# A change to a kernel

A Trainium2 kernel in raw Bass for eight cores. Each change is traced through the code before it is run; then its result is given, and at the end why.

## The inputs

The reference program's inputs, by name, type and shape, before any split over the cores:

~~~text
L0_attn_x: float32 [4, 2048, 2048]
L0_attn_wq: float32 [2048, 2048]
L0_attn_bq: float32 [2048]
L0_attn_wk: float32 [2048, 2048]
L0_attn_bk: float32 [2048]
L0_attn_wv: float32 [2048, 2048]
L0_attn_bv: float32 [2048]
L0_attn_gq: float32 [2048]
L0_attn_gk: float32 [2048]
L0_attn_w_mix: float32 [1, 5]
L0_attn_wo: float32 [2048, 2048]
L0_attn_bo: float32 [2048]
L0_ffn_w1: float32 [5632, 2048]
L0_ffn_w2: float32 [5632, 2048]
L0_ffn_w3: float32 [2048, 5632]
~~~

## The kernel

This version passes the check below. Parts that the changes do not touch are left out, as marked.

~~~python
import math
import numpy as np
import ml_dtypes
import concourse.bass as bass
import concourse.mybir as mybir
from concourse.bass_utils import run_bass_kernel_spmd
from contextlib import ExitStack
F32 = mybir.dt.float32
BF16 = mybir.dt.bfloat16
AX = mybir.AxisListType
ALU = mybir.AluOpType
ACT = mybir.ActivationFunctionType
L = 2048
DM = 2048
H = 16
HD = 128
HID = 5632
MYT = 1024
SCALE = float(HD) ** (-0.5)
EPS_RMS = 1e-6
EPS_LN = 1e-5
EPS_FFN = 1e-8
CH_SHIFTS = [0, 1, 2, 4, 8]
def compute_seq_shifts(num_shifts, max_len=2048):
# ... lines 25 to 30 left out
    else:
        positive = sorted(set((max(1, round(math.exp(math.log(max_s) * i / (half - 1)))) for i in range(half))))
        while len(positive) < half:
            new_vals = []
            for i in range(len(positive) - 1):
                mid = (positive[i] + positive[i + 1]) // 2
                if mid not in positive and mid not in new_vals:
                    new_vals.append(mid)
                if len(positive) + len(new_vals) >= half:
                    break
            if not new_vals:
                v = positive[-1] + 1
                while len(positive) + len(new_vals) < half and v <= max_s:
                    new_vals.append(v)
                    v += 1
# ... lines 46 to 51 left out
SEQ_SHIFTS = compute_seq_shifts(16, 2048)
NS = len(SEQ_SHIFTS)
DUP = 48
NW = DUP + 256
NST = 4
RW = 22
PARTS = [(0, 1), (2, 3)]
def key_groups():
    use = {}
    for si, s in enumerate(SEQ_SHIFTS):
        for t in range(8):
            use.setdefault(((t - s) // 8, (t - s) % 8), []).append((si, t))
    out = []
    for o in sorted({o for o, _ in use}):
# ... lines 66 to 75 left out
GROUPS = key_groups()
NG = len(GROUPS)
OFFS = sorted({g[0] for g in GROUPS})
def row_of(o):
    r = DUP + (o if o >= -DUP else o + 256)
    assert 0 <= r and r + 128 <= NW
    return r
STRIPS = ([("K", st, tuple(range(16)), 1) for st in range(4)]
# ... lines 84 to 89 left out
NSTRIP = len(STRIPS)
CB = [0]
for _s in STRIPS:
    CB.append(CB[-1] + len(_s[2]))
NU = 8 * NSTRIP
NQ0 = 160
NL0 = NU - 32
LASTP = len(PARTS) - 1
US_MM = 0.216
def unit(u):
    return STRIPS[u // 8] + (u % 8,)
S_OF = {(s[0], s[1], s[3]): i for i, s in enumerate(STRIPS)}
DV_N, AC_N, SQ_N = {}, {}, {}
# ... lines 103 to 110 left out
NKQ = len(SQ_N)
# ... lines 112 to 122 left out
            at = u0 - 7 + tb if tb <= 5 else u0 + tb - 6
            for q in range(4):
                per.setdefault(at, []).append(("X", half, tb, q))
    for S in range(1, NSTRIP):
        fu = 8 * S
        for i in range(len(STRIPS[S][2])):
            if S <= 20:
                at = fu - 7 + i if i < 6 else fu - 1
            else:
                at = fu - 8 + i
            per.setdefault(at, []).append(("W", S, i))
    out = []
    for at in sorted(per):
        for pc in per[at]:
            out.append(pc + (at,) if pc[0] == "X" else pc + (0, at))
    return out
FEED = feed_table()
NF = len(FEED)
W_IDX = {(p[1], p[2]): k for k, p in enumerate(FEED) if p[0] == "W"}
X_IDX = {}
for _k, _p in enumerate(FEED):
    if _p[0] == "X":
        X_IDX.setdefault((_p[1], _p[2], _p[3]), []).append(_k)
C_SC = 1.1
C_AV = 1.1
PAIRS = [(gi, bi, si, t) for gi, g in enumerate(GROUPS) for bi, prs in enumerate(g[2]) for (si, t) in prs]
NP = len(PAIRS)
GP = [0]
for _g in GROUPS:
    GP.append(GP[-1] + sum(len(x) for x in _g[2]))
RUNS = []
GR = [0]
for _gi, _g in enumerate(GROUPS):
    for _si in range(NS):
        _bt = [(bi, t) for bi, prs in enumerate(_g[2]) for (si, t) in prs if si == _si]
        for _i in range(0, len(_bt), 2):
            _b = _bt[_i:_i + 2]
            assert all(x[1] - x[0] == _b[0][1] - _b[0][0] for x in _b)
            assert len(_b) == 1 or _b[1][0] == _b[0][0] + 1
            RUNS.append((_gi, _b[0][0], _si, _b[0][1], len(_b)))
    GR.append(len(RUNS))
NR = len(RUNS)
assert sum(r[4] for r in RUNS) == NP
BG = ([("sc", st, i, C_SC * RUNS[i][4] + 0.3) for st in range(4) for i in range(NR)]
      + [("rmix", 0, 0, 6.0)]
      + [("sma", st, 0, 3.0) for st in range(4)] + [("smb", st, 0, 2.5) for st in range(4)]
      + [("av", st, i, C_AV) for st in range(4) for i in range(NP)])
S_SSQ = 8 * (S_OF[("Q", 3, 0)] + 1) + 1
def make_plan():
    slots = []
    pos = 0
    debt = 0.0
    nu = 0
    trq = []
    tr_slot = {}
    prev_cost = 0.0
    need = [[(st, tb) for st in PARTS[p] for tb in range(8)] for p in range(len(PARTS))]
    while nu < NU:
        v = len(slots)
        u = None
        if nu < NQ0:
            u = nu
        else:
            p = (nu - NQ0) // 32
            if all(k in tr_slot for k in need[p]):
                u = nu
        tr = []
        done_bg = pos >= len(BG)
        while trq and v >= NQ0 - 8 + trq[0][1] and len(tr) < ((8 if done_bg else 2) if u is None else 1):
            tr.append(trq.pop(0))
        for k in tr:
            tr_slot[k] = v
        if u is None:
            T = 4.0
            nf = 0
        else:
            T = len(STRIPS[u // 8][2]) * 3 * US_MM
            nf = sum(1 for f in FEED if f[4] == u)
        avail = T - prev_cost - 0.8 * nf + debt
        a = pos
        while pos < len(BG) and avail > 0:
            kind, st, i, c = BG[pos]
            if kind == "sc" and v < 8 * S_OF[("Q", st, 0)] + 9:
                break
            if kind == "rmix" and v < S_SSQ + 8:
                break
            if kind == "av" and (v < 137 + 8 * st or (st >= 2 and (st - 2, 7) not in tr_slot)
                                 or (st >= 2 and tr_slot[(st - 2, 7)] >= v)):
                break
            avail -= c
            pos += 1
            if kind == "av" and i == NP - 1:
                trq += [(st, tb) for tb in range(8)]
        debt = min(avail, 0.0)
        slots.append({"u": u, "bg": (a, pos), "tr": tr})
        prev_cost = 0.8 * len(tr)
        if u is not None:
            k = STRIPS[u // 8][0]
            prev_cost += {"K": 0.9, "Q": 6.0, "V": 0.0}.get(k, 2.4 if u >= NL0 else 0.0)
            nu += 1
    assert pos == len(BG) and not trq
    return slots
PLAN = make_plan()
NSLOT = len(PLAN)
SLOT_OF = {s["u"]: v for v, s in enumerate(PLAN) if s["u"] is not None}
SM_SLOT = {}
for _v, _s in enumerate(PLAN):
    for _i in range(*_s["bg"]):
        if BG[_i][0] == "sma":
            SM_SLOT[BG[_i][1]] = _v
TR_N = {}
for _s in PLAN:
    for _k in _s["tr"]:
        TR_N[_k] = len(TR_N)
NTR0 = len(TR_N)
GT = 528
GAM = {}
_g = 0
for _v in range(2, NSLOT - 34):
    for _i in range(0 if PLAN[_v]["u"] is not None and _v < 160 and _v % 8 == 7 else 3):
        if _g < GT:
            GAM.setdefault(_v, []).append(_g)
            _g += 1
assert _g == GT
S_GAM = max(max(GAM), SM_SLOT[3]) + 1
TR_BEFORE = sum(len(_s["tr"]) for _s in PLAN[:S_GAM])
FW = [(w, 0, h) for w in (0, 1) for h in (0, 1)]
for _c in range(44):
    if _c + 1 < 44:
        FW += [(w, _c + 1, h) for w in (0, 1) for h in (0, 1)]
    if _c >= 1:
        FW += [(2, _c - 1, h) for h in (0, 1)]
FW += [(2, 43, h) for h in (0, 1)]
FW_N = {f: i for i, f in enumerate(FW)}
GC = 4
def ap(t, off, dims, p0=0, np_=128):
    a = t.ap()
    return bass.AP(tensor=a.tensor, offset=a.offset + p0 * a.ap[0][0] + off,
                   ap=[[a.ap[0][0], np_]] + [list(d) for d in dims])
def dap(t_ap, off, dims):
    return bass.AP(tensor=t_ap.tensor, offset=off, ap=[list(d) for d in dims])
def build_nc(debug=False):
    nc = bass.Bass("TRN2", target_bir_lowering=False)
    ins = {}
    for nm, shp in [
        ("xT", [2, 8, 128, 2048]), ("xn", [8, 128, 2048]),
        ("wq", [4, 16, 128, 512]), ("wk", [4, 16, 128, 512]), ("wv", [4, 16, 128, 512]),
        ("wo", [4, 16, 128, 512]),
        ("bq", [DM]), ("bk", [DM]), ("bv", [DM]), ("bo", [DM]), ("gq", [DM]), ("gk", [DM]),
        ("wmix", [1, 5]), ("w1", [44, 128, 2048]), ("w2", [44, 128, 2048]), ("w3", [44, 128, 2048]),
        ("cid", [128, 128]), ("cones", [128, 128]),
    ]:
        ins[nm] = nc.dram_tensor(nm, shp, F32, kind="ExternalInput").ap()
    y_out = nc.dram_tensor("y", [8, 128, 2048], F32, kind="ExternalOutput").ap()
    k_h = nc.dram_tensor("k_h", [4, 8, NW, 512], F32).ap()
    v_h = nc.dram_tensor("v_h", [4, 8, NW, 512], F32).ap()
    rk_h = nc.dram_tensor("rk_h", [NW, 8], F32).ap()
    p_h = nc.dram_tensor("p_h", [4, 8, 128, 512], F32).ap()
    base = (nc._sbuf_addr_for_side("left") + 63) // 64 * 64
    top = nc._sbuf_addr_for_side("right")
    o = [base]
    def sb(name, cols, dt=F32, at=None):
        nb = cols * (2 if dt == BF16 else 4)
        if at is None:
            at = o[0]
            o[0] += (nb + 31) // 32 * 32
            assert o[0] <= top, name
        return nc.alloc_sbuf_tensor_at(name, [128, cols], dt, offset=at)
# ... lines 291 to 294 left out
    gacc = sb("gacc", GT)
    gcol = sb("gcol", 4)
    th = sb("th", 8)
    ssq = sb("ssq", 96)
    rr = sb("rr", 24)
# ... lines 300 to 311 left out
    acc = sb("acc", 16384)
    ab = [sb("ab0", 4096, at=o_acc), sb("ab1", 4096, at=o_acc + 49152)]
    kv = sb("kv", 6144, at=o_acc + 16384)
    cst = sb("cst", 2048, at=o_acc + 40960)
    o_w = o[0]
# ... lines 317 to 319 left out
    ev = sb("ev", 1024)
    pad = sb("pad", 544)
    o_sc = o[0]
    sc = sb("sc", 2048)
    gam = sb("gam", 1536)
    junk = sb("junk", 512)
    fw = sb("fw", 4096, at=o_sc)
    q12 = [sb("q12_%d" % i, 2048, BF16, at=o_w + 2048 * s) for i, s in enumerate((10, 12, 16, 18))]
    qa = sb("qa", 1024, BF16, at=o_w + 2048 * 14)
    sig = [sb("sig0", 512, at=o_w + 2048 * 15), pad]
    sth = [sb("sth%d" % i, 2048, BF16, at=o_w + 4096 * i) for i in range(5)]
    assert o_stg == o_w + RW * 2048
    q3 = [sb("q3_%d" % i, 2048, BF16, at=o_w + 2048 * 20 + 4096 * i) for i in range(4)]
    es = ExitStack()
    bank = [es.enter_context(nc.psum_tensor("bank%d" % i, [128, 512], F32))[:] for i in range(6)]
    pair = es.enter_context(nc.psum_tensor("pair", [128, 1024], F32))
    bank += [pair[:, 0:512], pair[:, 512:1024]]
    def sem(name):
        return es.enter_context(nc.semaphore(name))
    c_ld = sem("c_ld")
    stg_ld = [sem("stg_ld%d" % i) for i in range(4)]
    ac_hi = sem("ac_hi")
    dv_lo = sem("dv_lo")
    pe_u = sem("pe_u")
    pe_w = sem("pe_w")
    dv_ev = sem("dv_ev")
    ac_ev = sem("ac_ev")
    ac_sq = sem("ac_sq")
    dv_q = sem("dv_q")
    k_st = [[sem("k_st%d%d" % (st, b)) for b in range(2)] for st in range(4)]
    v_st = [[sem("v_st%d%d" % (st, b)) for b in range(2)] for st in range(4)]
    p_st = [sem("p_st%d" % b) for b in range(2)]
    cst_ld = [sem("cst_ld%d" % i) for i in range(4)]
    kv_ld = [sem("kv_ld%d" % i) for i in range(3)]
    dv_s = sem("dv_s")
    dv_p = sem("dv_p")
    gam_ld = [sem("gam_ld%d" % i) for i in range(3)]
    ac_g = sem("ac_g")
    dv_g = sem("dv_g")
    pe_g = sem("pe_g")
    dv_r = sem("dv_r")
    ac_r = sem("ac_r")
    rk_st = sem("rk_st")
    rk_ld = sem("rk_ld")
    dv_sm = sem("dv_sm")
    ac_ex = sem("ac_ex")
    dv_sb = sem("dv_sb")
    pe_tr = sem("pe_tr")
    ac_tr = sem("ac_tr")
    dv_tr = sem("dv_tr")
    p_ld = [sem("p_ld%d" % i) for i in range(4)]
    x_ld = [sem("x_ld%d" % i) for i in range(2)]
    bo_ld = sem("bo_ld")
    dv_xr = sem("dv_xr")
    dv_bo = sem("dv_bo")
    dv_ln = sem("dv_ln")
    ac_ln = sem("ac_ln")
    dv_x2 = sem("dv_x2")
    fw_ld = [sem("fw_ld%d" % i) for i in range(4)]
    dv_fq = sem("dv_fq")
    pe_g1 = sem("pe_g1")
    ac_sg = sem("ac_sg")
    dv_mu = sem("dv_mu")
# ... lines 383 to 390 left out
    def wait_unit(e, u):
        S, tb = u // 8, u % 8
        if tb < 7:
            e.wait_ge(pe_u, 7 * S + tb + 1)
        else:
            e.wait_ge(pe_w, CB[S + 1])
    def wait_evac(e, u):
        if u in DV_N:
            e.wait_ge(dv_ev, DV_N[u])
        else:
            e.wait_ge(ac_ev, AC_N[u])
    def ev_sem(u):
        kind, st, _, half, tb = unit(u)
        if kind == "K":
            return k_st[st][tb % 2], (32 * (tb // 2 + 1) if half == 1 else 128 + 16 * (tb // 2 + 1))
        if kind == "V":
            return v_st[st][tb % 2], (64 + 32 * (tb // 2 + 1) if half == 1 else 16 * (tb // 2 + 1))
        return p_st[tb % 2], 16 * ((u - NQ0) // 2 + 1)
    def wait_ev(e, u):
        if u < 2:
            return
        kind = unit(u - 2)[0]
        if kind != "Q":
            s, val = ev_sem(u - 2)
            e.wait_ge(s, val)
        if kind in ("K", "Q"):
            e.wait_ge(ac_sq, SQ_N[u - 2])
        if kind == "Q":
            e.wait_ge(dv_q, q_count(u - 2))
    def q_count(u):
        return 8 * unit(u)[1] + unit(u)[4] + 1
    def bank_of(u):
        return bank[u % 6]
    def xs_ap(tb, lo, j, n=1):
        return ap(xs, tb * 4096 + lo * 2048 + j * 128, [[1, 128 * n]])
    def w_ap(ci, lo):
        return ap(ws, (ci % RW) * 1024 + lo * 512, [[1, 512]])
    def acc_ap(ds, tb):
        return ap(acc, ds * 4096 + tb * 512, [[1, 512]])
    def feeds_of(u):
        return [k for k in range(NF) if FEED[k][4] == u]
    FEEDS = {u: [] for u in range(-1, NU)}
    for k in range(NF):
        FEEDS[FEED[k][4]].append(k)
    def piece_dst(k, lo):
        f = FEED[k]
        if f[0] == "W":
            return w_ap(CB[f[1]] + f[2], lo)
        return xs_ap(f[2], lo, 4 * f[3], 4)
    KV_CNT = {}
    kvn = [0, 0, 0]
    for kvi in range(8):
        for gi, g in enumerate(GROUPS):
            r = kvi * NG + gi
            kvn[r % 3] += 16
            KV_CNT[r] = kvn[r % 3]
    K_CST = {}
    Q_CST = {}
    BV_CST = {}
# ... lines 450 to 459 left out
    for st in range(4):
        cn[st] += 16
        BV_CST[st] = cn[st]
    RK_CNT = 16 * len(OFFS)
# ... lines 464 to 466 left out
    def _(e):
        st_ = {"lo": 0, "tr": 0}
        def need_piece(k):
            if k + 1 > st_["lo"]:
                e.wait_ge(dv_lo, k + 1)
                st_["lo"] = k + 1
        def proj(u):
            kind, st, js, half, tb = unit(u)
            S = u // 8
# ... lines 476 to 485 left out
            for i, j in enumerate(js):
                if tb == 0:
                    need_piece(W_IDX[(S, i)])
                if u < NQ0 and S in (0, 4, 16) and j % 4 == 0:
                    lst = X_IDX[(half, tb, j // 4)]
                    need_piece(lst[1] if S == 16 else lst[0])
# ... lines 492 to 499 left out
        def tr_ao(st, tb):
            n = TR_N[(st, tb)]
            if n == TR_BEFORE:
                e.wait_ge(dv_g, 2)
            elif n == 0:
                e.wait_ge(dv_s, 4 * NR)
            if tb == 0:
                e.wait_ge(dv_p, (st + 1) * NP)
            if n >= 2:
                e.wait_ge(dv_tr, n - 1)
            for h in range(4):
                m = e.transpose(bank[6 + n % 2][:, h * 128:(h + 1) * 128],
                                ap(ab[st % 2], tb * 512 + h * 128, [[1, 128]]), ident[:])
            m.then_inc(pe_tr, 1)
        def tr_x2(tb):
            e.wait_ge(dv_x2, tb + 1)
            for ds in range(4):
                n = NTR0 + 4 * tb + ds
                e.wait_ge(dv_tr, n - 1)
                for h in range(4):
                    m = e.transpose(bank[6 + n % 2][:, h * 128:(h + 1) * 128],
                                    ap(acc, ds * 4096 + tb * 512 + h * 128, [[1, 128]]), ident[:])
                m.then_inc(pe_tr, 1)
        XB = (2, 3)
        YB = (4, 5)
        def first(c, q):
            w, hf = q % 2, q // 2
            bk = bank[(YB if w else XB)[hf]]
            if c == 0:
                if w == 0:
# ... lines 530 to 535 left out
            for j in range(16):
                if hf == 0 and j % 8 == 0:
                    e.wait_ge(dv_fq, FW_N[(w, c, j // 8)] + 1)
                qw = ap(q12[(2 * c + w) % 4], j * 128, [[1, 128]])
# ... lines 540 to 545 left out
        def second(g):
            e.wait_ge(dv_fq, FW_N[(2, GC * g + GC - 1, 1)] + 1)
            for tb in range(8):
                if tb % 4 == 0:
                    e.wait_ge(dv_sl, 2 * (GC * g + GC - 1) + tb // 4 + 1)
                for ds in range(4):
                    n = g * 32 + tb * 4 + ds
                    bk = bank[G2[n % 4]]
                    if n >= 4:
                        e.wait_ge(dv_ad, n - 3)
# ... lines 556 to 565 left out
        e.wait_ge(c_ld, 48)
        for v in range(NSLOT + 2):
            u = PLAN[v]["u"] if v < NSLOT else None
            if u is not None:
                proj(u)
            if v == NSLOT:
                first(0, 0)
            if v == NSLOT + 1:
                first(0, 1)
            if v == S_GAM:
                e.wait_ge(dv_g, 1)
                if TR_BEFORE:
                    e.wait_ge(dv_tr, TR_BEFORE)
                e.matmul(bank[6][:, 0:3], ones[:], gcol[:, 0:3], start=True, stop=True).then_inc(pe_g, 1)
            if v < NSLOT:
                for st, tb in PLAN[v]["tr"]:
                    tr_ao(st, tb)
            tb = v - (NSLOT - 8) - 2
            if 0 <= tb < 8:
                tr_x2(tb)
        for c in range(44):
            for q in range(2 if c == 0 else 0, 4):
                first(c, q)
            if c % GC == 0 and c > 0:
                second(c // GC - 1)
        second(44 // GC - 1)
    @bl.vector
    def _(e):
        vs = {"p": 0}
        def self_p(val):
            if val > vs["p"]:
                e.wait_ge(dv_p, val)
                vs["p"] = val
        def evac(u):
            kind, st, js, half, tb = unit(u)
            bk = bank_of(u)
            eb = ap(ev, (u % 2) * 512, [[1, 512]])
            if kind == "K":
                wait_unit(e, u)
                wait_ev(e, u)
                t_, val = K_CST[u // 8]
                if tb == 0:
                    e.wait_ge(cst_ld[t_], val)
                e.tensor_tensor(eb, bk, ap(cst, t_ * 512, [[1, 512]]), ALU.add).then_inc(dv_ev, 1)
            elif kind == "Q":
                wait_unit(e, u)
                wait_ev(e, u)
                if tb == 0:
                    for t_ in (1, 2, 3):
                        e.wait_ge(cst_ld[t_], Q_CST[u // 8][t_])
                    if st >= 2:
                        e.wait_ge(dv_s, (st - 1) * NR)
                e.tensor_tensor(eb, bk, ap(cst, 512, [[1, 512]]), ALU.add).then_inc(dv_ev, 1)
                e.drain(fusable=True)
                e.tensor_tensor(ap(pad, 8, [[136, 4], [1, 128]]),
                                ap(ev, (u % 2) * 512, [[128, 4], [1, 128]]),
                                ap(cst, 1024, [[128, 4], [1, 128]]), ALU.mult)
                e.drain(fusable=True)
                e.tensor_copy(ap(pad, 0, [[136, 4], [1, 8]]), ap(pad, 128, [[136, 4], [1, 8]]))
                qm = ap(ab[st % 2], tb * 512, [[128, 4], [1, 128]])
                e.tensor_scalar(qm, ap(pad, 8, [[136, 4], [1, 128]]), wm[:, 0:1], None, ALU.mult)
                for ci in range(1, 5):
                    e.drain(fusable=True)
                    e.scalar_tensor_tensor(qm, ap(pad, 8 - CH_SHIFTS[ci], [[136, 4], [1, 128]]),
                                           wm[:, ci:ci + 1], qm, ALU.mult, ALU.add)
                e.drain(fusable=True)
                e.tensor_tensor(qm, qm, ap(cst, 1536, [[128, 4], [1, 128]]), ALU.mult).then_inc(dv_q, 1)
            elif u >= NL0:
                i = u - NL0
                ds = st
                wait_unit(e, u)
                if tb == 0:
                    e.wait_ge(p_ld[ds], 16)
                e.tensor_tensor(acc_ap(ds, tb), bk, acc_ap(ds, tb), ALU.add).then_inc(dv_ev, 1)
                e.wait_ge(x_ld[u % 2], 16 * (i // 2 + 1))
                e.drain(fusable=True)
                e.tensor_tensor(acc_ap(ds, tb), acc_ap(ds, tb), eb, ALU.add).then_inc(dv_xr, 1)
                if tb == 0:
                    e.wait_ge(bo_ld, 16 * (ds + 1))
                e.drain(fusable=True)
                e.tensor_tensor(acc_ap(ds, tb), acc_ap(ds, tb), pad[:, 0:512], ALU.add).then_inc(dv_bo, 1)
        def low(k):
            e.wait_ge(ac_hi, k + 1)
            e.tensor_tensor(piece_dst(k, 1), ap(stg, (k % 4) * 512, [[1, 512]]), piece_dst(k, 0),
                            ALU.subtract).then_inc(dv_lo, 1)
        def tr_low(n, tb, j0):
            e.wait_ge(ac_tr, n + 1)
            e.tensor_tensor(xs_ap(tb, 1, j0, 4), bank[6 + n % 2], xs_ap(tb, 0, j0, 4),
                            ALU.subtract).then_inc(dv_tr, 1)
        def kv_wait(kvi, gi):
            r = kvi * NG + gi
            e.wait_ge(kv_ld[r % 3], KV_CNT[r])
        def score(st, i):
            gi, b0, si, t0, n = RUNS[i]
            r = st * NG + gi
            if i == 0:
                e.wait_ge(dv_q, 8 * st + 8)
            if i == GR[gi]:
                kv_wait(st, gi)
            e.drain(fusable=True)
            e.tensor_tensor(pair[:, 0:512 * n], ap(ab[st % 2], t0 * 512, [[1, 512 * n]]),
                            ap(kv, (r % 3) * 2048 + b0 * 512, [[1, 512 * n]]), ALU.mult)
            e.drain(fusable=True)
            e.tensor_reduce(ap(sc, st * 512 + t0 * 64 + si, [[64, n], [16, 4]]),
                            ap(pair, 0, [[512, n], [128, 4], [1, 128]]), AX.X, ALU.add).then_inc(dv_s, 1)
        last_av = {}
        def attend(st, i):
            gi, bi, si, t = PAIRS[i]
            n = st * NP + i
            r = (4 + st) * NG + gi
            if i == 0:
                e.wait_ge(dv_sb, st + 1)
                e.wait_ge(cst_ld[st], BV_CST[st])
                if st >= 2:
                    e.wait_ge(pe_tr, max(TR_N[(st - 2, x)] for x in range(8)) + 1)
            if i == GP[gi]:
                kv_wait(4 + st, gi)
            fresh = (st, t) not in last_av
            if not fresh:
                self_p(last_av[(st, t)] + 1)
            last_av[(st, t)] = n
            for h in range(4):
                dst = ap(ab[st % 2], t * 512 + h * 128, [[1, 128]])
                m = e.scalar_tensor_tensor(
                    dst, ap(kv, (r % 3) * 2048 + bi * 512 + h * 128, [[1, 128]]),
                    ap(sc, st * 512 + (t * 4 + h) * 16 + si, [[1, 1]]),
                    ap(cst, st * 512 + h * 128, [[1, 128]]) if fresh else dst, ALU.mult, ALU.add)
            m.then_inc(dv_p, 1)
        def rmix():
            e.wait_ge(rk_ld, RK_CNT)
            e.wait_ge(ac_r, 1)
            e.tensor_scalar(rt[:, 0:8], rr[:, 16:24], SCALE, None, ALU.mult)
            e.drain(fusable=True)
            for si, s in enumerate(SEQ_SHIFTS):
                t0 = 0
                while t0 < 8:
                    of, tp = (t0 - s) // 8, (t0 - s) % 8
                    n = min(8 - t0, 8 - tp)
                    e.tensor_tensor(ap(rmat, t0 * 16 + si, [[16, n]]), rt[:, t0:t0 + n],
                                    ap(rkg, OFFS.index(of) * 8 + tp, [[1, n]]), ALU.mult)
                    t0 += n
        def soft_a(st):
            s3 = ap(sc, st * 512, [[64, 8], [16, 4], [1, 16]])
            e.drain(fusable=True)
            e.tensor_tensor(s3, s3, ap(rmat, 0, [[16, 8], [0, 4], [1, 16]]), ALU.mult)
            e.drain(fusable=True)
            s2 = ap(sc, st * 512, [[16, 32], [1, 16]])
            e.tensor_reduce(mx[:, 0:32], s2, AX.X, ALU.max)
            e.drain(fusable=True)
            e.tensor_tensor(s2, s2, ap(mx, 0, [[1, 32], [0, 16]]), ALU.subtract).then_inc(dv_sm, 1)
        def soft_b(st):
            s2 = ap(sc, st * 512, [[16, 32], [1, 16]])
            e.wait_ge(ac_ex, st + 1)
            e.drain(fusable=True)
            e.tensor_reduce(mx[:, 0:32], s2, AX.X, ALU.add)
            e.drain(fusable=True)
            e.reciprocal(mx[:, 0:32], mx[:, 0:32])
            e.drain(fusable=True)
            e.tensor_tensor(s2, s2, ap(mx, 0, [[1, 32], [0, 16]]), ALU.mult).then_inc(dv_sb, 1)
        def stats(tb, st_t, mv_t, rs_t, done):
            e.drain(fusable=True)
            for ds in range(4):
                e.bn_stats(st_t[:, tb * 24 + ds * 6: tb * 24 + ds * 6 + 6], acc_ap(ds, tb))
            e.drain(fusable=True)
            e.bn_aggr(mv_t[:, 2 * tb:2 * tb + 2], st_t[:, tb * 24:tb * 24 + 24])
            e.drain(fusable=True)
            e.tensor_scalar(rs_t[:, 2 * tb:2 * tb + 1], mv_t[:, 2 * tb + 1:2 * tb + 2], EPS_LN, None, ALU.add)
            e.drain(fusable=True)
            e.reciprocal(rs_t[:, 2 * tb:2 * tb + 1], rs_t[:, 2 * tb:2 * tb + 1]).then_inc(done, 1)
        def norm(tb, mv_t, rs_t, ready, done):
            e.wait_ge(ready, tb + 1)
            a4 = ap(acc, tb * 512, [[4096, 4], [1, 512]])
            e.drain(fusable=True)
            e.tensor_scalar(a4, a4, mv_t[:, 2 * tb:2 * tb + 1], rs_t[:, 2 * tb + 1:2 * tb + 2],
                            ALU.subtract, ALU.mult).then_inc(done, 1)
        def quant(f):
            w, c, h = FW[f]
            dst = ap((q12[(2 * c + w) % 4] if w < 2 else q3[c % 4]), h * 1024, [[1, 1024]])
            src = ap(fw, (f % 4) * 1024, [[1, 1024]])
            e.wait_ge(fw_ld[f % 4], 16 * (f // 4 + 1))
            if w < 2 and c >= 2:
                e.wait_ge(pe_g1, 4 * (c - 1))
            if w == 2 and c >= 4:
                e.wait_ge(pe_g2, 32 * (c // 4))
            if f == 0:
                e.wait_ge(pe_w, CB[NSTRIP - 2])
            if w == 0 and c == 1 and h == 0:
                e.wait_ge(pe_w, CB[NSTRIP])
            if w == 2 and c == 0 and h == 0:
                e.wait_ge(dv_xr, 32)
            e.drain(fusable=True)
            e.tensor_scalar(qa[:], src, th[:, 4 + w:5 + w], None, ALU.is_lt)
            e.drain(fusable=True)
            e.scalar_tensor_tensor(dst, src, th[:, w:w + 1], qa[:], ALU.is_gt, ALU.subtract).then_inc(dv_fq, 1)
        def gate(c, hf):
            e.wait_ge(ac_sg, 2 * c + hf + 1)
            e.wait_ge(pe_g1, 4 * c + 2 * hf + 2)
            e.tensor_tensor(sig[hf][:, 0:512], sig[hf][:, 0:512], bank[(4, 5)[hf]], ALU.mult).then_inc(dv_mu, 1)
        def hid_low(c, hf):
            e.wait_ge(ac_sh, 2 * c + hf + 1)
            e.tensor_tensor(ap(sth[c % 5], 1024 + hf * 512, [[1, 512]]), sig[hf][:, 0:512],
                            ap(sth[c % 5], hf * 512, [[1, 512]]), ALU.subtract).then_inc(dv_sl, 1)
        def add2(g, tb):
            for ds in range(4):
                n = g * 32 + tb * 4 + ds
                e.wait_ge(pe_g2, n + 1)
                if n >= 1:
                    e.wait_ge(dv_ad, n)
                e.tensor_tensor(acc_ap(ds, tb), bank[(0, 1, 6, 7)[n % 4]], acc_ap(ds, tb),
                                ALU.add).then_inc(dv_ad, 1)
        e.wait_ge(c_ld, 48)
        for k in FEEDS[-1]:
            low(k)
        for v in range(NSLOT + 3):
            pu = PLAN[v - 1]["u"] if 1 <= v <= NSLOT else None
            u = PLAN[v]["u"] if v < NSLOT else None
            if pu is not None:
                evac(pu)
            tb = v - (NSLOT - 8) - 2
            if 0 <= tb < 8:
                norm(tb, lnmv, lnrs, ac_ln, dv_x2)
            if 1 <= v <= NSLOT:
                for st, tb in PLAN[v - 1]["tr"]:
                    tr_low(TR_N[(st, tb)], tb, 4 * st)
            tb = v - (NSLOT - 8) - 3
            if 0 <= tb < 8:
                for ds in range(4):
                    tr_low(NTR0 + 4 * tb + ds, tb, 4 * ds)
            if u is not None:
                for k in FEEDS[u]:
                    low(k)
            tb = v - (NSLOT - 8) - 1
            if 0 <= tb < 8:
                stats(tb, lnst, lnmv, lnrs, dv_ln)
            if u is not None and NSLOT - 16 + 2 <= v < NSLOT - 16 + 6:
                quant(v - (NSLOT - 16 + 2))
            if v == S_SSQ:
                e.wait_ge(ac_sq, NKQ)
                e.tensor_reduce(rt[:, 0:24], ap(ssq, 0, [[4, 24], [1, 4]]), AX.X, ALU.add)
                e.drain(fusable=True)
                e.tensor_scalar(rt[:, 0:24], rt[:, 0:24], 1.0 / DM, EPS_RMS, ALU.mult, ALU.add)
                e.drain(fusable=True)
                e.reciprocal(rt[:, 0:24], rt[:, 0:24]).then_inc(dv_r, 1)
            if v == S_GAM:
                e.wait_ge(ac_g, GT)
                e.tensor_reduce(gcol[:, 0:3], ap(gacc, 0, [[176, 3], [1, 176]]), AX.X, ALU.add).then_inc(dv_g, 1)
            if v == S_GAM + 1:
                e.wait_ge(pe_g, 1)
                e.tensor_scalar(gcol[:, 0:3], bank[6][:, 0:3], 1.0 / (HID * DM), EPS_FFN, ALU.mult, ALU.add)
                e.drain(fusable=True)
                e.tensor_scalar(th[:, 0:3], gcol[:, 0:3], 0.5, None, ALU.mult)
                e.tensor_scalar(th[:, 4:7], gcol[:, 0:3], -0.5, None, ALU.mult).then_inc(dv_g, 1)
            if v < NSLOT:
                for b in range(*PLAN[v]["bg"]):
                    kind, st, i, _ = BG[b]
                    if kind == "sc":
                        score(st, i)
                    elif kind == "av":
                        attend(st, i)
                    elif kind == "rmix":
                        e.wait_ge(dv_s, 4 * NR)
                        rmix()
                    elif kind == "sma":
                        soft_a(st)
                    elif kind == "smb":
                        soft_b(st)
        for c in range(44):
            if c + 1 < 44:
                for w in (0, 1):
                    for h in (0, 1):
                        quant(FW_N[(w, c + 1, h)])
            gate(c, 0)
            if c >= 1:
                quant(FW_N[(2, c - 1, 0)])
            hid_low(c, 0)
            if c >= 1:
                quant(FW_N[(2, c - 1, 1)])
            gate(c, 1)
            hid_low(c, 1)
            if c % GC == 0 and c > 0:
                for tb in range(8):
                    add2(c // GC - 1, tb)
# ... lines 848 to 856 left out
    def _(e):
        def unit_work(u):
# ... lines 859 to 861 left out
            if kind in ("K", "Q"):
                e.wait_ge(dv_ev, DV_N[u])
                col = ((64 + tb * 4 + st) if kind == "Q" else (half * 32 + tb * 4 + st))
                if kind == "K":
                    e.dma_start(out=dap(k_h, ((st * 8 + tb) * NW + DUP + half * 128) * 512, [[512, 128], [1, 512]]),
                                in_=eb).then_inc(k_st[st][tb % 2], 16)
                    if half == 1:
                        e.dma_start(out=dap(k_h, (st * 8 + tb) * NW * 512, [[512, DUP], [1, 512]]),
                                    in_=ap(ev, (u % 2) * 512, [[1, 512]], 128 - DUP, DUP)).then_inc(k_st[st][tb % 2], 16)
                e.drain(fusable=True)
                e.activation(junk[:], eb, ACT.Square, accum_out=ssq[:, col:col + 1]).then_inc(ac_sq, 1)
            elif u < NL0:
                wait_unit(e, u)
                wait_ev(e, u)
                e.activation(eb, bk, ACT.Copy).then_inc(ac_ev, 1)
                e.wait_ge(ac_ev, AC_N[u])
                if kind == "V":
                    dst = dap(v_h, ((st * 8 + tb) * NW + DUP + half * 128) * 512, [[512, 128], [1, 512]])
                    e.dma_start(out=dst, in_=eb).then_inc(v_st[st][tb % 2], 16)
                    if half == 1:
                        e.dma_start(out=dap(v_h, (st * 8 + tb) * NW * 512, [[512, DUP], [1, 512]]),
                                    in_=ap(ev, (u % 2) * 512, [[1, 512]], 128 - DUP, DUP)).then_inc(v_st[st][tb % 2], 16)
                else:
                    dst = dap(p_h, (st * 8 + tb) * 65536, [[512, 128], [1, 512]])
                    e.dma_start(out=dst, in_=eb).then_inc(p_st[tb % 2], 16)
        def high(k):
            f = FEED[k]
            e.wait_ge(stg_ld[k % 4], 16 * (k // 4 + 1))
            if f[0] == "W":
                ci = CB[f[1]] + f[2]
                if ci >= RW:
                    e.wait_ge(pe_w, ci - RW + 1)
            elif f[4] >= 8:
                wait_unit(e, (24 if f[1] == 0 else 120) + f[2])
            e.activation(piece_dst(k, 0), ap(stg, (k % 4) * 512, [[1, 512]]), ACT.Copy).then_inc(ac_hi, 1)
        def tr_high(n, tb, j0):
            e.wait_ge(pe_tr, n + 1)
            if n < NTR0:
                wait_unit(e, 152 + tb)
            e.activation(xs_ap(tb, 0, j0, 4), bank[6 + n % 2], ACT.Copy).then_inc(ac_tr, 1)
        def root(tb, rs_t, ready, done):
            e.wait_ge(ready, tb + 1)
            e.activation(rs_t[:, 2 * tb + 1:2 * tb + 2], rs_t[:, 2 * tb:2 * tb + 1], ACT.Sqrt).then_inc(done, 1)
        for k in FEEDS[-1]:
            high(k)
        for v in range(NSLOT + 3):
            pu = PLAN[v - 1]["u"] if 1 <= v <= NSLOT else None
            u = PLAN[v]["u"] if v < NSLOT else None
            if 1 <= v <= NSLOT:
                for st, tb in PLAN[v - 1]["tr"]:
                    tr_high(TR_N[(st, tb)], tb, 4 * st)
            tb = v - (NSLOT - 8) - 3
            if 0 <= tb < 8:
                for ds in range(4):
                    tr_high(NTR0 + 4 * tb + ds, tb, 4 * ds)
            if pu is not None:
                unit_work(pu)
            if u is not None:
                for k in FEEDS[u]:
                    high(k)
            tb = v - (NSLOT - 8) - 1
            if 0 <= tb < 8:
                root(tb, lnrs, dv_ln, ac_ln)
            if v == S_SSQ:
                e.wait_ge(dv_r, 1)
                e.activation(rr[:, 0:24], rt[:, 0:24], ACT.Sqrt).then_inc(ac_r, 1)
                e.wait_ge(ac_r, 1)
                e.dma_start(out=dap(rk_h, DUP * 8, [[8, 128], [1024, 2], [1, 8]]),
                            in_=ap(rr, 0, [[8, 2], [1, 8]])).then_inc(rk_st, 16)
                e.dma_start(out=dap(rk_h, 0, [[8, DUP], [1, 8]]),
                            in_=ap(rr, 8, [[1, 8]], 128 - DUP, DUP)).then_inc(rk_st, 16)
            for st in range(4):
                if SM_SLOT[st] == v:
                    e.wait_ge(dv_sm, st + 1)
                    e.activation(ap(sc, st * 512, [[1, 512]]), ap(sc, st * 512, [[1, 512]]),
                                 ACT.Exp).then_inc(ac_ex, 1)
            for g in GAM.get(v, []):
                e.wait_ge(gam_ld[g % 3], 16 * (g // 3 + 1))
                gt = ap(gam, (g % 3) * 512, [[1, 512]])
                e.activation(gt, gt, ACT.Abs, accum_out=gacc[:, g:g + 1]).then_inc(ac_g, 1)
        for c in range(44):
            for hf in range(2):
                e.wait_ge(pe_g1, 4 * c + 2 * hf + 1)
                if c >= 1:
                    e.wait_ge(dv_sl, 2 * (c - 1) + hf + 1)
                elif hf == 0:
                    e.wait_ge(pe_w, CB[NSTRIP])
                    e.wait_ge(dv_bo, 32)
                e.activation(sig[hf][:, 0:512], bank[(2, 3)[hf]], ACT.Sigmoid).then_inc(ac_sg, 1)
                e.wait_ge(dv_mu, 2 * c + hf + 1)
                if c >= 5:
                    e.wait_ge(pe_g2, 32 * ((c - 5) // GC + 1))
                e.activation(ap(sth[c % 5], hf * 512, [[1, 512]]), sig[hf][:, 0:512],
                             ACT.Copy).then_inc(ac_sh, 1)
        for tb in range(8):
            root(tb, lnrs2, dv_l2, ac_l2)
    @bl.gpsimd
    def _(e):
        for kvi in range(8):
            st = kvi % 4
            src = k_h if kvi < 4 else v_h
            for b in range(2):
                e.wait_ge((k_st if kvi < 4 else v_st)[st][b], 192)
            for gi, (of, tp0, blocks) in enumerate(GROUPS):
                r = kvi * NG + gi
                nb = len(blocks)
                if r >= 3:
                    if r - 3 < 4 * NG:
                        e.wait_ge(dv_s, ((r - 3) // NG) * NR + GR[(r - 3) % NG + 1])
                    else:
                        e.wait_ge(dv_p, ((r - 3) // NG - 4) * NP + GP[(r - 3) % NG + 1])
                e.dma_start(out=ap(kv, (r % 3) * 2048, [[512, nb], [1, 512]]),
                            in_=dap(src, ((st * 8 + tp0) * NW + row_of(of)) * 512,
                                    [[512, 128], [NW * 512, nb], [1, 512]])).then_inc(kv_ld[r % 3], 16)
    @bl.sync
    def _(e):
        def piece(k):
            f = FEED[k]
            if k >= 4:
                e.wait_ge(dv_lo, k - 3)
            if f[0] == "W":
                kind, st, js, _ = STRIPS[f[1]]
                w = ins[{"K": "wk", "Q": "wq", "V": "wv"}.get(kind, "wo")]
                src = dap(w, (st * 16 + js[f[2]]) * 65536, [[512, 128], [1, 512]])
            else:
                src = dap(ins["xT"], (f[1] * 8 + f[2]) * 262144 + f[3] * 512, [[2048, 128], [1, 512]])
            e.dma_start(out=ap(stg, (k % 4) * 512, [[1, 512]]), in_=src).then_inc(stg_ld[k % 4], 16)
        def tile_in(dst_t, name, st):
            e.dma_start(out=ap(cst, dst_t * 512, [[1, 512]]),
                        in_=dap(ins[name], st * 512, [[0, 128], [1, 512]])).then_inc(cst_ld[dst_t], 16)
        def gam_in(g):
            if g >= 3:
                e.wait_ge(ac_g, g - 2)
            e.dma_start(out=ap(gam, (g % 3) * 512, [[1, 512]]),
                        in_=dap(ins[("w1", "w2", "w3")[g // 176]], ((g % 176) // 4) * 262144 + (g % 4) * 512,
                                [[2048, 128], [1, 512]])).then_inc(gam_ld[g % 3], 16)
        def xres(i):
            u = NL0 + i
            ds, tb = unit(u)[1], unit(u)[4]
            if i >= 2:
                e.wait_ge(dv_xr, i - 1)
            e.dma_start(out=ap(ev, (u % 2) * 512, [[1, 512]]),
                        in_=dap(ins["xn"], tb * 262144 + ds * 512, [[2048, 128], [1, 512]])).then_inc(x_ld[u % 2], 16)
        def bo_in(ds):
            if ds >= 1:
                e.wait_ge(dv_bo, 8 * ds)
            e.dma_start(out=pad[:, 0:512], in_=dap(ins["bo"], ds * 512, [[0, 128], [1, 512]])).then_inc(bo_ld, 16)
        def fw_in(f):
            w, c, h = FW[f]
            if f >= 4:
                e.wait_ge(dv_fq, f - 3)
            e.dma_start(out=ap(fw, (f % 4) * 1024, [[1, 1024]]),
                        in_=dap(ins[("w1", "w2", "w3")[w]], c * 262144 + h * 1024,
                                [[2048, 128], [1, 1024]])).then_inc(fw_ld[f % 4], 16)
# ... lines 1016 to 1025 left out
        for g in range(3):
            gam_in(g)
        for v in range(NSLOT):
            u = PLAN[v]["u"]
            if u is None:
                for g in GAM.get(v, []):
                    if g + 3 < GT:
# ... lines 1033 to 1035 left out
            if u == NL0:
                for b in range(2):
                    e.wait_ge(p_st[b], 16 * (NL0 - NQ0) // 2)
                e.wait_ge(dv_p, 4 * NP)
                e.wait_ge(pe_tr, NTR0)
                for ds in range(4):
# ... lines 1042 to 1049 left out
            for g in GAM.get(v, []):
                if g + 3 < GT:
                    gam_in(g + 3)
            if tb == 1 and S in (1, 2):
                e.wait_ge(dv_ev, 8 * S)
                tile_in((S + 1) % 2, "bk", S + 1)
            if tb == 1 and S == 3:
                e.wait_ge(dv_ev, 24)
                tile_in(0, "bk", 0)
            if tb == 1 and STRIPS[S][0] == "Q" and STRIPS[S][1] < 3:
                e.wait_ge(dv_ev, DV_N[8 * S_OF[("K", STRIPS[S][1], 0)] + 7])
                tile_in(0, "bk", STRIPS[S][1] + 1)
            if tb == 1 and STRIPS[S][0] == "K" and S >= 4:
                if STRIPS[S][1] >= 1:
                    e.wait_ge(dv_q, 8 * STRIPS[S][1])
# ... lines 1065 to 1077 left out
            if u >= NL0:
                i = u - NL0
                if i == 12:
                    e.wait_ge(dv_g, 2)
                    for f in range(4):
                        fw_in(f)
                if i + 2 < 32:
                    xres(i + 2)
                if tb == 7 and st_next(u) is not None:
                    bo_in(st_next(u))
        for f in range(4, len(FW)):
# ... lines 1089 to 1093 left out
        e.wait_ge(y_st, 128)
    blk.__exit__(None, None, None)
    return nc
def st_next(u):
    return STRIPS[u // 8 + 1][1] if u // 8 + 1 < NSTRIP else None
def strip_w(w):
    return np.asarray(w).reshape(4, 512, 16, 128).transpose(0, 2, 3, 1)
def make_core_inputs(inputs, core, shared):
    b = core // 2
    R = (core % 2) * MYT
    x = np.roll(np.asarray(inputs["L0_attn_x"])[b], -R, axis=0)
    xr = x.reshape(2, 128, 8, 16, 128)
    d = dict(shared)
    d["xT"] = xr.transpose(0, 2, 4, 3, 1).reshape(2, 8, 128, 2048)
    d["xn"] = x[:MYT].reshape(128, 8, 2048).transpose(1, 0, 2)
    return {k: np.ascontiguousarray(v) for k, v in d.items()}
def make_shared(inputs):
    d = {
# ... lines 1112 to 1122 left out
    }
    return {k: np.ascontiguousarray(v) for k, v in d.items()}
_ldw_patched = [False]
def _patch_ldw_opt():
    if _ldw_patched[0]:
        return
    import concourse.bass_utils as _bu
    _orig = _bu.run_command
    def _patched(argv, **kw):
        argv = ["--enable-ldw-opt=true" if a == "--enable-ldw-opt=false" else a for a in argv]
        return _orig(argv, **kw)
    _bu.run_command = _patched
    _ldw_patched[0] = True
def kernel(**inputs):
    _patch_ldw_opt()
# ... lines 1138 to 1142 left out
    for c in range(8):
        b = c // 2
        R = (c % 2) * MYT
# ... lines 1146 to 1152 left out
~~~

## The check

Each version is built for the chip and then run in the instruction-level simulator with its race detector on. The run must end, and the outputs must be finite and agree with the reference within bounds. A version can fail by a data race, a semaphore race, a deadlock, NaN or inf, wrong values, a read of memory that it has not written, or a refusal by the build. The simulator fills memory that was never written with NaN and refuses most reads of bytes that still belong to an earlier tile.

## Change 1, to the kernel above

~~~diff
--- before.py
+++ after.py
@@ -147,6 +147,14 @@
 C_AV = 1.1
 PAIRS = [(gi, bi, si, t) for gi, g in enumerate(GROUPS) for bi, prs in enumerate(g[2]) for (si, t) in prs]
 NP = len(PAIRS)
+C_AD = 0.78
+def by_dve(i):
+    return i % 2 == 0 or all(p[3] != PAIRS[i][3] for p in PAIRS[:i])
+PROD = {}
+for _st in range(4):
+    for _i in range(NP):
+        if not by_dve(_i):
+            PROD[(_st, _i)] = len(PROD)
 GP = [0]
 for _g in GROUPS:
     GP.append(GP[-1] + sum(len(x) for x in _g[2]))
@@ -166,7 +174,7 @@
 BG = ([("sc", st, i, C_SC * RUNS[i][4] + 0.3) for st in range(4) for i in range(NR)]
       + [("rmix", 0, 0, 6.0)]
       + [("sma", st, 0, 3.0) for st in range(4)] + [("smb", st, 0, 2.5) for st in range(4)]
-      + [("av", st, i, C_AV) for st in range(4) for i in range(NP)])
+      + [("av", st, i, C_AV if by_dve(i) else C_AD) for st in range(4) for i in range(NP)])
 S_SSQ = 8 * (S_OF[("Q", 3, 0)] + 1) + 1
 def make_plan():
     slots = []
@@ -253,6 +261,7 @@
     if _c >= 1:
         FW += [(2, _c - 1, h) for h in (0, 1)]
 FW += [(2, 43, h) for h in (0, 1)]
+PROD_AT = {k: p for p, k in PROD.items()}
 FW_N = {f: i for i, f in enumerate(FW)}
 GC = 4
 def ap(t, off, dims, p0=0, np_=128):
@@ -352,6 +361,7 @@
     cst_ld = [sem("cst_ld%d" % i) for i in range(4)]
     kv_ld = [sem("kv_ld%d" % i) for i in range(3)]
     dv_s = sem("dv_s")
+    ac_pr = sem("ac_pr")
     dv_p = sem("dv_p")
     gam_ld = [sem("gam_ld%d" % i) for i in range(3)]
     ac_g = sem("ac_g")
@@ -684,6 +694,12 @@
             if not fresh:
                 self_p(last_av[(st, t)] + 1)
             last_av[(st, t)] = n
+            if (st, i) in PROD:
+                k = PROD[(st, i)]
+                e.wait_ge(ac_pr, k + 1)
+                dst = ap(ab[st % 2], t * 512, [[1, 512]])
+                e.tensor_tensor(dst, dst, (junk, pad)[k % 2][:, 0:512], ALU.add).then_inc(dv_p, 1)
+                return
             for h in range(4):
                 dst = ap(ab[st % 2], t * 512 + h * 128, [[1, 128]])
                 m = e.scalar_tensor_tensor(
@@ -781,6 +797,12 @@
             u = PLAN[v]["u"] if v < NSLOT else None
             if pu is not None:
                 evac(pu)
+            if v == S_GAM + 1:
+                e.wait_ge(pe_g, 1)
+                e.tensor_scalar(gcol[:, 0:3], bank[6][:, 0:3], 1.0 / (HID * DM), EPS_FFN, ALU.mult, ALU.add)
+                e.drain(fusable=True)
+                e.tensor_scalar(th[:, 0:3], gcol[:, 0:3], 0.5, None, ALU.mult)
+                e.tensor_scalar(th[:, 4:7], gcol[:, 0:3], -0.5, None, ALU.mult).then_inc(dv_g, 1)
             tb = v - (NSLOT - 8) - 2
             if 0 <= tb < 8:
                 norm(tb, lnmv, lnrs, ac_ln, dv_x2)
@@ -809,12 +831,6 @@
             if v == S_GAM:
                 e.wait_ge(ac_g, GT)
                 e.tensor_reduce(gcol[:, 0:3], ap(gacc, 0, [[176, 3], [1, 176]]), AX.X, ALU.add).then_inc(dv_g, 1)
-            if v == S_GAM + 1:
-                e.wait_ge(pe_g, 1)
-                e.tensor_scalar(gcol[:, 0:3], bank[6][:, 0:3], 1.0 / (HID * DM), EPS_FFN, ALU.mult, ALU.add)
-                e.drain(fusable=True)
-                e.tensor_scalar(th[:, 0:3], gcol[:, 0:3], 0.5, None, ALU.mult)
-                e.tensor_scalar(th[:, 4:7], gcol[:, 0:3], -0.5, None, ALU.mult).then_inc(dv_g, 1)
             if v < NSLOT:
                 for b in range(*PLAN[v]["bg"]):
                     kind, st, i, _ = BG[b]
@@ -899,6 +915,20 @@
             if n < NTR0:
                 wait_unit(e, 152 + tb)
             e.activation(xs_ap(tb, 0, j0, 4), bank[6 + n % 2], ACT.Copy).then_inc(ac_tr, 1)
+        def product(st, i):
+            gi, bi, si, t = PAIRS[i]
+            k = PROD[(st, i)]
+            r = (4 + st) * NG + gi
+            e.wait_ge(kv_ld[r % 3], KV_CNT[r])
+            e.wait_ge(dv_sb, st + 1)
+            if k >= 2:
+                kst, ki = PROD_AT[k - 2]
+                e.wait_ge(dv_p, kst * NP + ki + 1)
+            for h in range(4):
+                m = e.activation((junk, pad)[k % 2][:, h * 128:(h + 1) * 128],
+                                 ap(kv, (r % 3) * 2048 + bi * 512 + h * 128, [[1, 128]]), ACT.Copy,
+                                 scale=ap(sc, st * 512 + (t * 4 + h) * 16 + si, [[1, 1]]))
+            m.then_inc(ac_pr, 1)
         def root(tb, rs_t, ready, done):
             e.wait_ge(ready, tb + 1)
             e.activation(rs_t[:, 2 * tb + 1:2 * tb + 2], rs_t[:, 2 * tb:2 * tb + 1], ACT.Sqrt).then_inc(done, 1)
@@ -935,6 +965,10 @@
                     e.wait_ge(dv_sm, st + 1)
                     e.activation(ap(sc, st * 512, [[1, 512]]), ap(sc, st * 512, [[1, 512]]),
                                  ACT.Exp).then_inc(ac_ex, 1)
+            for b in (range(*PLAN[v]["bg"]) if v < NSLOT else ()):
+                kind, st, i, _ = BG[b]
+                if kind == "av" and (st, i) in PROD:
+                    product(st, i)
             for g in GAM.get(v, []):
                 e.wait_ge(gam_ld[g % 3], 16 * (g // 3 + 1))
                 gt = ap(gam, (g % 3) * 512, [[1, 512]])
~~~

### Trace

1. Hunks, in order.
 - `C_AD`, `by_dve`, `PROD`: number the pairs whose multiply moves to ScalarE. The key is (st, i).
 - `BG`: "av" costs 0.78 for those pairs, so `PLAN`, `SLOT_OF`, `TR_N`, `GAM`, `S_GAM` and `TR_BEFORE` may change.
 - `PROD_AT`: inverse of `PROD`. New semaphore `ac_pr`.
 - `attend`: for a product pair, wait `ac_pr`, one 512-wide add from `junk` (even k) or `pad` (odd k) into `ab`, increment `dv_p`.
 - VectorE `S_GAM + 1` block (bank 6, `gcol`, `th`, `dv_g`): moved from after the statistics to just after `evac(pu)`.
 - `product`: waits on `kv_ld`, `dv_sb`, `dv_p`; four Copy activations with a [128,1] scale; increments `ac_pr`. Called in slot v after Exp and before the gamma tiles.

2. Values. `by_dve(i)` is true for even i and for the first pair of each t. `fresh` is true under the same first-of-t test, so a product pair always finds an initialised `dst`. The old result is kv × sc + dst; the new one is Copy(kv × sc), then dst + product. The scale index `(t * 4 + h) * 16 + si` and kv offset `bi * 512 + h * 128` match the VectorE form. Bias rows enter only through fresh pairs. The arithmetic agrees.

3. Operand legality. ACTIVATE takes a scale as a per-partition [128,1] operand, as the Trainium skill's ScalarE page states. `ap(sc, ..., [[1, 1]])` is [128,1] fp32. `junk` is 512 wide and `pad` 544; both are SBUF. `tensor_tensor` has two SBUF inputs starting at partition 0, so no quadrant mismatch. No SBUF is allocated.

4. First trips of the handshake. k=0 writes `junk`, k=1 writes `pad`, neither waiting on `dv_p`. VectorE adds k=0 after `ac_pr >= 1`. k=2 waits `dv_p >= kst * NP + ki + 1`, where (kst, ki) is product 0. Every `attend` increments `dv_p` once, so that count is exactly product 0's add finished. A middle trip k uses k-2 the same way, also across an st boundary, since the value is global. The last k is consumed before `dv_p` reaches 4·NP. Does one increment on the fourth activation cover all four? ScalarE is strict FIFO and the increment is attached to the last activation itself; closed.

5. Read-after-write on `ab`. Before the product branch, `self_p(last_av[(st, t)] + 1)` waits for the previous write of that t. The branch returns after `last_av` is set, so the next pair of that t waits for the add. Closed.

6. Who else holds `junk` and `pad`? `junk` takes the Square outputs of K and Q units. VectorE waits `ac_sq, NKQ` at `S_SSQ`, before `soft_b` raises `dv_sb`, and `product` waits `dv_sb, st + 1`; ordered. `pad` is read and written by Q evacuation on VectorE; `score` waits `dv_q`, and softmax follows with drains, so `dv_sb` orders this too. Later, `fw` covers `sc`, `gam` and `junk`: 2048 + 1536 + 512 = 4096 columns. `fw_in` first runs in the last 32 units, after sync waited `dv_p, 4 * NP` at `u == NL0`. The first `bo_in` into `pad` is in omitted lines. The later ones follow NL0, and `sig[1]` is written after `dv_bo`.

7. `kv` reuse. ScalarE waits `KV_CNT[r]` before reading. Could gpsimd overwrite buffer r%3 early? It waits `dv_p` up to the last pair of group r. VectorE works in order, and each product pair's add waits its `ac_pr`, so all products of that group have finished. The same chain stops r+3 from incrementing `kv_ld[r % 3]` before ScalarE's wait has passed, so no mixed DMA increments.

8. `sc`. Exp is by ScalarE, then VectorE's `soft_b` normalises and increments `dv_sb`; all four weights are final before `product(st, ...)`. Later access is only the `fw` load of step 6.

9. Plan size: can `assert _g == GT` now fail? 528 tiles at three per slot need 176 slots, plus up to 20 skipped slots, so NSLOT must be about 232 or more. NU is 224. The attention work is 512 pairs if NS is 16, about 563 µs before. Fewer than half the pairs save 0.32 each, so at most about 80 µs go. Scores still cost more than 563 µs, so attention starts only around slot 148. Two st need about 245 µs with roughly 100 available before slot 160; the rest uses empty slots of 4 µs, about 35, and the second part adds more. NSLOT stays near 280. The assertion holds by estimate.

10. The moved block. `GAM` ends near slot 198, giving `S_GAM` about 199. With cheaper attention, st 1's transposes now fall near 195 to 202, so a transpose can share slot `S_GAM`. Then `tr_ao` waits `dv_g, 2`, and VectorE's `tr_low` for that transpose is in slot `S_GAM + 1`. In the old position it would precede the increment and hang; now the increment precedes `tr_low`. Does the block wait on something blocked? `pe_g` follows `proj(u)`, `dv_g >= 1` and `dv_tr >= TR_BEFORE`. The last transposes counted there are lowered in VectorE slot `S_GAM`, before the first `dv_g`. `evac(pu)` needs only PE's slot `S_GAM` projection, which precedes the transposes. Closed.

11. Bank 6. Transposes after the matmul stay behind `dv_g >= 2`, attached to the second `th` write, after the bank read. If `TR_BEFORE` were 0, the `elif n == 0` wait on `dv_s` would be skipped, but `S_GAM` exceeds `SM_SLOT[3]`, so scores already finished. `gcol` is overwritten after `pe_g`, so PE's read is over, and the drain before `th` remains.

12. ScalarE against VectorE, slot v. VectorE's work before background needs `ac_hi` and `ac_tr`, issued by ScalarE before its products. Products need VectorE adds of slot v or earlier, in the same order. At `S_GAM` VectorE waits `ac_g, GT`; those tiles lie in ScalarE slots below `S_GAM`. In `S_GAM + 1` ScalarE's `tr_high` waits on PE, which waits on VectorE's moved block; VectorE's slot `S_GAM` adds need only ScalarE's slot `S_GAM` products, already before that. No cycle.

13. V data. V strip st at 16 + st finishes in unit 135 + 8·st, handled in ScalarE slot 136 + 8·st; attention is barred until `137 + 8 * st`. So both V stores are issued before ScalarE can block on `kv_ld`. The strip order rests on partly omitted lines but agrees with the `152 + tb` waits. Closed.

14. Weighing. No fault was found. The riskiest new access is ScalarE rewriting `pad` and `junk` while VectorE adds from them, closed by `e.wait_ge(dv_p, kst * NP + ki + 1)`. The moved `S_GAM + 1` block closes the hang that the shifted plan could open. Remaining doubt lies in the estimated plan and the omitted first `bo_in`. The forecast is a pass.

Verdict before the run: it passes the check (chance of passing: 83 in 100).

### Result

The version passed the check. It also gave the right result on a Trainium2 chip.

## Why change 1 passed

A near version deadlocked:

~~~text
DeadlockException: Deadlock detected!
simulate(): machine quiescent with 5 timeline(s) still parked — deadlock:
  Core 0: DVE waits for ACT, ACT waits for PE, PE waits for DVE.
  Core 0: DVE is stuck at I-23675 (EventSemaphore, just before kernel.py:663): ac_tr (Sem155) is 12 and must be >= 13. ACT I-32296 (Activation, kernel.py:917) would add 1, but comes 2 instructions after I-32294, where ACT is stuck; 51 more instructions would add to it.
[cut]
~~~

From that version to this one:

~~~diff
--- before.py
+++ after.py
@@ -798,4 +798,10 @@
             if pu is not None:
                 evac(pu)
+            if v == S_GAM + 1:
+                e.wait_ge(pe_g, 1)
+                e.tensor_scalar(gcol[:, 0:3], bank[6][:, 0:3], 1.0 / (HID * DM), EPS_FFN, ALU.mult, ALU.add)
+                e.drain(fusable=True)
+                e.tensor_scalar(th[:, 0:3], gcol[:, 0:3], 0.5, None, ALU.mult)
+                e.tensor_scalar(th[:, 4:7], gcol[:, 0:3], -0.5, None, ALU.mult).then_inc(dv_g, 1)
             tb = v - (NSLOT - 8) - 2
             if 0 <= tb < 8:
@@ -826,10 +832,4 @@
                 e.wait_ge(ac_g, GT)
                 e.tensor_reduce(gcol[:, 0:3], ap(gacc, 0, [[176, 3], [1, 176]]), AX.X, ALU.add).then_inc(dv_g, 1)
-            if v == S_GAM + 1:
-                e.wait_ge(pe_g, 1)
-                e.tensor_scalar(gcol[:, 0:3], bank[6][:, 0:3], 1.0 / (HID * DM), EPS_FFN, ALU.mult, ALU.add)
-                e.drain(fusable=True)
-                e.tensor_scalar(th[:, 0:3], gcol[:, 0:3], 0.5, None, ALU.mult)
-                e.tensor_scalar(th[:, 4:7], gcol[:, 0:3], -0.5, None, ALU.mult).then_inc(dv_g, 1)
             if v < NSLOT:
                 for b in range(*PLAN[v]["bg"]):
~~~

The likeliest place to break was slot `S_GAM`. PE runs `if n == TR_BEFORE: e.wait_ge(dv_g, 2)` before the first transpose not counted in `TR_BEFORE`, so that its bank 6 or 7 traffic stays behind VectorE's read of the `gcol` sums in bank 6. VectorE supplies the second `dv_g` in slot `S_GAM + 1`, where it also lowers the transposes planned in slot `S_GAM`. Now the moved block stands before `tr_low` and needs only `pe_g`, which PE issues before that transpose.

The near version had the block after `tr_low`. Its message shows VectorE wanting `ac_tr` 13, so `tr_low` with n = 12, which is st 1, tb 4. ACT stands two instructions before an Activation that adds to `ac_tr`, fitting the `pe_tr` wait in `tr_high`. PE's line is cut; likely it held at `dv_g >= 2`, with `TR_BEFORE` 12. VectorE could not reach the increment, closing the circle.

The original kernel had the same late block; it passed, so its dearer plan presumably put no transpose in slot `S_GAM`. The cheaper `C_AD` moved them. The deciding rule, that an engine queue cannot reach an increment standing behind its own blocked wait, follows from the code; the message shows the circle, and the repair that passed moved only that block.

For the product buffers, `e.wait_ge(dv_p, kst * NP + ki + 1)` guards reuse. The near version on a chip: not run.

The trace in hindsight. The forecast was right. Step 10 decided it, naming the hang in the old position.

One slot off there: "`GAM` ends near slot 198, giving `S_GAM` about 199". Slots 2 to 197 are 196, less 20 skipped, times 3 gives 528, so it ends at 197 and `S_GAM` is 198 if `SM_SLOT[3]` is no later.

Also in step 10, "`evac(pu)` needs only PE's slot `S_GAM` projection": with st 1's transposes pending, `need[0]` leaves that slot without a unit, so no evacuation occurs and the sentence is moot.

Step 8, "Later access is only the `fw` load": `attend` and `product` still read `sc`.

Step 9 was an estimate; the pass settles `assert _g == GT`. Steps 6 (first `bo_in`) and 13 (strip order) leaned on left-out lines; the runs showed no fault there.

To carry over. When a cost change re-plans slots in a kernel with static queues, check each one-off wait (here `dv_g >= 2`) against its increment: the increment must stand, on its own engine, before any wait that depends on the work it releases.
